# A change to a kernel

A Trainium2 kernel in Tile. Each change is traced through the code before it is run; then its result is given, and at the end why.

## The inputs

From the reference program:

~~~python
kernel_name = 'mk_conv_seq_d4_conv_nchw64_578b1a'
~~~

The reference program's inputs, by name, type and shape:

~~~text
x: float32 [4, 64, 64, 64]
L0_conv_dwh_w: float32 [64, 1, 3, 1]
L0_conv_dwh_b: float32 [64]
L0_conv_dww_w: float32 [64, 1, 1, 3]
L0_conv_dww_b: float32 [64]
L0_conv_conv_w: float32 [64, 64, 1, 1]
L0_conv_conv_b: float32 [64]
L0_conv_bn_g: float32 [64]
L0_conv_bn_b: float32 [64]
L0_conv_bn_m: float32 [64]
L0_conv_bn_v: float32 [64]
L0_conv_ln_g: float32 [64]
L0_conv_ln_b: float32 [64]
L0_conv_in_proj_w: float32 [256, 64]
L0_conv_convd_w: float32 [128, 1, 4]
L0_conv_convd_b: float32 [128]
L0_conv_x_proj_w: float32 [36, 128]
L0_conv_dt_proj_w: float32 [128, 4]
L0_conv_dt_proj_b: float32 [128]
L0_conv_A_log: float32 [128, 16]
L0_conv_Dp: float32 [128]
L0_conv_out_proj_w: float32 [64, 128]
L1_conv_hd_w: float32 [96, 64]
L1_conv_hm_in_w: float32 [384, 96]
L1_conv_hm_conv_w: float32 [192, 1, 4]
L1_conv_hm_conv_b: float32 [192]
L1_conv_hm_xproj_w: float32 [198, 192]
L1_conv_hm_dproj_w: float32 [192, 6]
L1_conv_hm_dproj_b: float32 [192]
L1_conv_hm_A_log: float32 [192, 96]
L1_conv_hm_D: float32 [192]
L1_conv_hm_out_w: float32 [96, 192]
L1_conv_hu_w: float32 [64, 96]
L1_conv_hn_gamma: float32 [64]
L1_conv_hn_beta: float32 [64]
L1_conv_hn_mean: float32 [64]
L1_conv_hn_var: float32 [64]
L1_conv_wd_w: float32 [96, 64]
L1_conv_wm_in_w: float32 [384, 96]
L1_conv_wm_conv_w: float32 [192, 1, 4]
L1_conv_wm_conv_b: float32 [192]
L1_conv_wm_xproj_w: float32 [198, 192]
L1_conv_wm_dproj_w: float32 [192, 6]
L1_conv_wm_dproj_b: float32 [192]
L1_conv_wm_A_log: float32 [192, 96]
L1_conv_wm_D: float32 [192]
L1_conv_wm_out_w: float32 [96, 192]
L1_conv_wu_w: float32 [64, 96]
L1_conv_wn_gamma: float32 [64]
L1_conv_wn_beta: float32 [64]
L1_conv_wn_mean: float32 [64]
L1_conv_wn_var: float32 [64]
L2_conv_w1: float32 [32, 64, 3, 3]
L2_conv_b1: float32 [32]
L2_conv_w2: float32 [9, 32, 1, 1]
L2_conv_b2: float32 [9]
L3_conv_in_proj_w: float32 [256, 64]
L3_conv_conv_w: float32 [128, 4]
L3_conv_conv_b: float32 [128]
L3_conv_x_proj_w: float32 [36, 128]
L3_conv_dt_proj_w: float32 [128, 4]
L3_conv_dt_proj_b: float32 [128]
L3_conv_A_log: float32 [128, 16]
L3_conv_D: float32 [128]
L3_conv_out_proj_w: float32 [64, 128]
L3_conv_proj_w: float32 [64, 64]
L3_conv_proj_b: float32 [64]
L3_conv_ln_g: float32 [64]
L3_conv_ln_b: float32 [64]
~~~

## The kernel

This version passes the check below. Parts that the changes do not touch are left out, as marked.

~~~python
import math
from collections import deque
from contextlib import ExitStack
import concourse.bass as bass
import concourse.tile as tile
from concourse import mybir
from concourse._compat import with_exitstack
from concourse.masks import make_identity
F32 = mybir.dt.float32
AF = mybir.ActivationFunctionType
ALU = mybir.AluOpType
AX = mybir.AxisListType
PSUM = bass.MemoryType.PSUM
# ... lines 14 to 16 left out
NB, C, H, W = 4, 64, 64, 64
HW = H * W
TOK = 512
NCH = HW // TOK
ROWS = TOK // W
DIN = 128
NST = 16
D1, N1 = 192, 96
DH = D1 // 2
QT = 256
QS = QT // 64
NQ = HW // QT
NTL = QT // 128
NT1 = HW // 128
NH = N1 // 2
GC = 48
UN = 8
NBK = N1 // UN
UC = 2 * D1
SPARE = 512 - UC
SHIFT = 18.0
LN_EPS = math.log(1e-6)
ATANH = (
    1.999999670871089,
    0.666760028445399,
# ... lines 42 to 56 stand in the diff
        nc = self.nc
        self.const = ctx.enter_context(tc.tile_pool(name="const", bufs=1))
        self.xp = ctx.enter_context(tc.tile_pool(name="xp", bufs=1))
        with tc.tile_pool(name="setup", bufs=1) as sp, tc.tile_pool(
# ... lines 61 to 68 stand in the diff
        )
    def ctile(self, shape, name):
        return self.const.tile(shape, F32, name=name, tag=name)
    def load(self, pool, name, shape):
        t = pool.tile(shape, F32, name=f"t_{name}", tag=f"t_{name}")
        self.nc.sync.dma_start(t, self.a[name])
        return t
    def rsqrt_eps(self, out, in_, eps, t):
        nc = self.nc
        nc.scalar.activation(out, in_, AF.Ln, bias=eps * 2.0**-46, scale=2.0**-46)
        nc.scalar.activation(out, out, AF.Exp, bias=self.unscale[0 : out.shape[0]], scale=-0.5)
# ... lines 80 to 108 stand in the diff
        for i in reversed(traced):
            if i.name == last.get("seen"):
                break
            new.append(i)
        for i in reversed(new):
            if i.engine in ENGINES:
                if i.engine in last:
                    self.tc.add_manual_dep(
                        i, last[i.engine].name,
                        mybir.DependencyInfo(
                            mybir.DependencyClass.NoSync, mybir.DependencyReason.DATA
                        ),
                        reason="in_order",
                    )
                last[i.engine] = i
        last["seen"] = traced[-1].name
    def mm(self, out, lhsT, rhs, start=True, stop=True):
        self.nc.tensor.matmul(out, lhsT=lhsT, rhs=rhs, start=start, stop=stop)
    def setup(self, sp, pp):
        nc = self.nc
        self.use_exp()
        self.unscale = self.ctile([128, 1], "unscale")
        nc.vector.memset(self.unscale, -23.0 * math.log(2.0))
        self.shift = self.ctile([128, 1], "shift")
        nc.vector.memset(self.shift, -SHIFT)
        self.ln_half = self.ctile([128, 1], "ln_half")
        nc.vector.memset(self.ln_half, -math.log(2.0))
        self.ln_eps = self.ctile([128, 1], "ln_eps")
        nc.vector.memset(self.ln_eps, LN_EPS)
        self.ident = ident = self.ctile([128, 128], "ident")
        make_identity(nc, ident)
        self.tri_in = ti = self.ctile([128, 128], "tri_in")
# ... lines 141 to 146 left out
        self.tri_after = ta = self.ctile([128, 128], "tri_after")
# ... lines 148 to 153 left out
        self.tri2 = t2 = self.ctile([128, 64], "tri2")
        nc.vector.tensor_tensor(t2, ti[:, 0:64], ti[:, 64:128], ALU.add)
# ... lines 156 to 159 left out
        nc.vector.tensor_tensor(
            m48, ident[0 : 64 + GC, 0:GC], ident[0 : 64 + GC, 64 : 64 + GC], ALU.add
        )
        self.mean64 = self.ctile([C, C], "mean64")
        nc.vector.memset(self.mean64, 1.0 / C)
        self.cen64 = self.ctile([C, C], "cen64")
        nc.vector.tensor_tensor(self.cen64, ident[0:C, 0:C], self.mean64, ALU.subtract)
        self.setup_l0(sp, pp)
        self.l1 = [self.setup_l1(sp, pp, d) for d in "wh"]
        self.l1_beta = self.ctile([C, 1], "l1_beta")
        nc.vector.tensor_tensor(self.l1_beta, self.l1[0]["beta"], self.l1[1]["beta"], ALU.add)
        self.l2_w1 = self.ctile([2 * C, 9, 32], "l2_w1")
        self.l2_b1 = self.ctile([C, 1], "l2_b1")
        self.l2_w2 = self.ctile([C, 2, 9], "l2_w2")
        nc.vector.memset(self.l2_w2, 0.0)
        self.l2_b2 = self.ctile([128, 9], "l2_b2")
        nc.sync.dma_start(self.l2_b2, self.a["l2_b2"].to_broadcast([128, 9]))
# ... lines 177 to 180 left out
        self.setup_l3(sp, pp)
    def bn_scale(self, out_s, out_b, g, b, m, v):
        nc = self.nc
        self.rsqrt_eps(out_s, v, 1e-5, out_b)
        nc.vector.scalar_tensor_tensor(out_s, out_s, -0.5, g, ALU.mult, ALU.mult)
        nc.vector.tensor_tensor(out_b, m, out_s, ALU.mult)
        nc.vector.tensor_tensor(out_b, b, out_b, ALU.subtract)
    def setup_mamba(self, sp, pp, n):
        nc = self.nc
        m = {}
        m["vec"] = vec = self.load(self.const, f"{n}_v128", [DIN, 7 + NST])
        m["A"] = A = self.ctile([DIN, NST], f"{n}_A")
        nc.scalar.activation(A, vec[:, 7:], AF.Exp)
        nc.vector.tensor_scalar(A, A, -1.0, None, ALU.mult)
        inx = self.load(sp, f"{n}_inx", [DIN, C])
        m["wk"] = wk = self.ctile([C, 4, DIN], f"{n}_wk")
        for k in range(4):
            wt = sp.tile([DIN, C], F32, name=f"{n}_wt{k}", tag="wt")
            nc.vector.tensor_scalar(wt, inx, vec[:, k : k + 1], None, ALU.mult)
            ps = pp.tile([128, 512], F32, name=f"{n}_pwk{k}", tag="ps")
            nc.tensor.transpose(ps[0:C, 0:DIN], wt, self.ident)
            nc.vector.tensor_copy(wk[:, k, :], ps[0:C, 0:DIN])
        m["wz"] = self.load(self.const, f"{n}_inz", [C, DIN])
        xdt = self.load(sp, f"{n}_xdt", [4, DIN])
        dtw = self.load(sp, f"{n}_dtw", [4, DIN])
        ps = pp.tile([128, 512], F32, name=f"{n}_pwdt", tag="ps")
# ... lines 207 to 213 stand in the diff
        nc = self.nc
        v = self.load(self.const, "l0_v64", [C, 15])
        col = lambda i: v[:, i : i + 1]
        cw = self.load(sp, "l0_conv", [C, C])
        taps = self.ctile([C, 5], "l0_taps")
        nc.vector.tensor_tensor(taps[:, 0:1], col(10), col(13), ALU.add)
        nc.vector.tensor_scalar(taps[:, 0:1], taps[:, 0:1], 1.0, None, ALU.add)
        for i, s in ((1, 9), (2, 11), (3, 12), (4, 14)):
            nc.vector.tensor_copy(taps[:, i : i + 1], col(s))
        self.l0_wt = self.ctile([C, 5, C], "l0_wt")
        for i in range(5):
            nc.vector.tensor_scalar(self.l0_wt[:, i, :], cw, taps[:, i : i + 1], None, ALU.mult)
        self.l0_s = self.ctile([C, 1], "l0_s")
        self.l0_b = self.ctile([C, 1], "l0_b")
        t = self.ctile([C, 2], "l0_t")
        nc.vector.tensor_tensor(t[:, 0:1], col(0), col(1), ALU.add)
        ps = pp.tile([128, 512], F32, name="l0_pb", tag="ps")
        self.mm(ps[0:C, 0:1], cw, t[:, 0:1])
        nc.vector.tensor_tensor(t[:, 1:2], ps[0:C, 0:1], col(2), ALU.add)
        nc.vector.tensor_tensor(t[:, 1:2], col(5), t[:, 1:2], ALU.subtract)
        self.bn_scale(self.l0_s, self.l0_b, col(3), col(4), t[:, 1:2], col(6))
        self.l0_g, self.l0_beta = self.ctile([C, 1], "l0_g"), col(8)
        nc.vector.tensor_scalar(self.l0_g, col(7), -0.5, None, ALU.mult)
        self.m0 = self.setup_mamba(sp, pp, "l0")
        self.l0_out = self.load(self.const, "l0_out", [DIN, C])
    def setup_l3(self, sp, pp):
        nc = self.nc
        v = self.load(self.const, "l3_v64", [C, 3])
        self.l3_g, self.l3_beta = self.ctile([C, 1], "l3_g"), v[:, 2:3]
        nc.vector.tensor_scalar(self.l3_g, v[:, 1:2], -0.5, None, ALU.mult)
        self.m3 = self.setup_mamba(sp, pp, "l3")
        nc.vector.memset(self.m3["state"], 0.0)
        ow = self.load(sp, "l3_out", [C, DIN])
        pw = self.load(sp, "l3_proj", [C, C])
        ps = pp.tile([128, 512], F32, name="l3_pp", tag="ps")
        self.mm(ps[:, 0:C], ow, pw)
        self.l3_p = self.ctile([DIN, C], "l3_p")
        nc.vector.tensor_copy(self.l3_p, ps[:, 0:C])
        mu = sp.tile([DIN, 1], F32, name="l3_mu")
        nc.vector.tensor_reduce(mu, self.l3_p, AX.X, ALU.add)
        nc.vector.tensor_scalar(mu, mu, 1.0 / C, None, ALU.mult)
        nc.vector.tensor_scalar(self.l3_p, self.l3_p, mu, None, ALU.subtract)
        ps = pp.tile([128, 512], F32, name="l3_pb", tag="ps")
        self.mm(ps[0:C, 0:1], self.cen64, v[:, 0:1])
        self.l3_pb = self.ctile([C, 1], "l3_pbc")
        nc.vector.tensor_copy(self.l3_pb, ps[0:C, 0:1])
        self.tail = self.ctile([C, 3], "tail")
        nc.vector.memset(self.tail, 0.0)
    def setup_l1(self, sp, pp, d):
# ... lines 263 to 266 left out
        ps = pp.tile([128, 512], F32, name=f"{n}_pin", tag="ps")
        P = slice(0, C) if d == "w" else slice(C, 2 * C)
        self.mm(ps[P, 0 : 2 * D1], hd, inw)
        w["wres"] = self.ctile([2 * C, D1], f"{n}_wres")[P]
        nc.vector.tensor_copy(w["wres"], ps[P, D1 : 2 * D1])
        cw = sp.tile([2 * C, 4, D1], F32, name=f"{n}_cw", tag="cw")[P]
        nc.sync.dma_start(cw, self.a[f"{n}_cw"].unsqueeze(0).to_broadcast([C, 4, D1]))
        w["wk"] = self.ctile([2 * C, 4, D1], f"{n}_wk")[P]
        for k in range(4):
            nc.vector.tensor_tensor(w["wk"][:, k, :], ps[P, 0:D1], cw[:, k, :], ALU.mult)
        w["cb"] = self.load(self.const, f"{n}_cb", [DH, 2])
        w["D"] = self.load(self.const, f"{n}_D", [DH, 2])
        xdt = self.load(sp, f"{n}_xdt", [6, D1])
        dtw = self.load(sp, f"{n}_dtw", [6, D1])
        w["wx"] = wx = self.ctile([DH, 2, D1], f"{n}_wx")
        for h in range(2):
            ps = pp.tile([128, 512], F32, name=f"{n}_pdt{h}", tag="ps")
            self.mm(ps[0:DH, 0:D1], xdt[:, h * DH : (h + 1) * DH], dtw)
            nc.vector.tensor_copy(wx[:, h, :], ps[0:DH, 0:D1])
        w["xbc"] = xbc = self.ctile([DH, 2, 2, N1 + 1], f"{n}_xbc")
        got = self.load(sp, f"{n}_xbc", [DH, 2, 2, N1])
        nc.vector.tensor_copy(xbc[:, :, :, 0:N1], got)
        nc.vector.tensor_copy(xbc[:, :, :, N1:], got[:, :, :, 0:1])
        w["dtb"] = self.ctile([128, D1], f"{n}_dtb")
        nc.sync.dma_start(w["dtb"], self.a[f"{n}_dtb"].to_broadcast([128, D1]))
        w["A"] = A = self.ctile([64 + GC, 2, N1], f"{n}_A")
        nc.vector.memset(A, 0.0)
        nc.sync.dma_start(A[0:GC], self.a[f"{n}_A"][0:GC])
        nc.sync.dma_start(A[64:], self.a[f"{n}_A"][GC:])
        nc.vector.tensor_scalar(A, A, -5.0, 5.0, ALU.max, ALU.min)
        nc.scalar.activation(A, A, AF.Exp)
        nc.vector.tensor_scalar(A, A, -1.0, -5.0, ALU.mult, ALU.max)
        bn = self.load(sp, f"{n}_bn", [C, 4])
        s = sp.tile([C, 1], F32, name=f"{n}_s", tag="s")
        w["beta"] = self.ctile([C, 1], f"{n}_beta")
        self.bn_scale(s, w["beta"], bn[:, 0:1], bn[:, 1:2], bn[:, 2:3], bn[:, 3:4])
        hu = self.load(sp, f"{n}_hu", [C, N1])
        nc.vector.tensor_scalar(hu, hu, s, None, ALU.mult)
        ps = pp.tile([128, 512], F32, name=f"{n}_phu", tag="ps")
        nc.tensor.transpose(ps[0:N1, 0:C], hu, self.ident[0:C, 0:C])
        huT = sp.tile([N1, C], F32, name=f"{n}_huT", tag="huT")
        nc.vector.tensor_copy(huT, ps[0:N1, 0:C])
        ow = self.load(sp, f"{n}_out", [N1, D1])
        w["wo"] = self.ctile([DH, 2, C], f"{n}_wo")
        for h in range(2):
            ps = pp.tile([128, 512], F32, name=f"{n}_pwo{h}", tag="ps")
# ... lines 313 to 486 stand in the diff
        nc.gpsimd.memset(x2[0:C], 0.0)
        with ExitStack() as ctx:
            p = {
                "A": ctx.enter_context(tc.tile_pool(name=f"b{b}_A", bufs=1)),
                "q": ctx.enter_context(tc.tile_pool(name=f"b{b}_q", bufs=2)),
                "u": ctx.enter_context(tc.tile_pool(name=f"b{b}_u", bufs=3)),
                "z": ctx.enter_context(tc.tile_pool(name=f"b{b}_z", bufs=2, space=PSUM)),
                "S": ctx.enter_context(tc.tile_pool(name=f"b{b}_S", bufs=1, space=PSUM)),
                "y": ctx.enter_context(tc.tile_pool(name=f"b{b}_y", bufs=1, space=PSUM)),
            }
            for d in range(2):
                self.scan1(b, d, p, x1, x2)
        return x2
    def scan1(self, b, d, p, x1, x2):
        nc, w = self.nc, self.l1[d]
        A3 = p["A"].tile([64 + GC, 2, N1 + 1, GC], F32, name=f"A3_{b}{d}", tag="A3")
        for x in range(2):
            for lo, hi in ((0, N1), (N1, N1 + 1)):
                shape = [64 + GC, hi - lo, GC]
                nc.vector.tensor_tensor(
                    A3[:, x, lo:hi],
                    w["A"][:, x, lo % N1 : lo % N1 + hi - lo].unsqueeze(2).to_broadcast(shape),
                    self.mask48.unsqueeze(1).to_broadcast(shape),
                    ALU.mult,
                )
        def tokens(q, k):
            i = q * QS
            return x1[d * C : (d + 1) * C, 3 + i : 3 + i + QS, k : k + W]
        def pre(q, cx):
            n = f"b{b}{d}_{q}"
            T = lambda shape, tag, **k: p["q"].tile(shape, F32, name=f"{n}_{tag}", tag=tag, **k)
            v = T([DH, 4, QT], "v", bufs=1)
            cx["us"] = us = T([DH, 4, QT], "us")
# ... lines 520 to 529 stand in the diff
            steps = []
            step = lambda me, *fs: steps.append((*(me or (None, None)), fs))
            STT = nc.vector.scalar_tensor_tensor
            half = lambda x: x.rearrange("p (b t) -> p b t", b=2)
            def conv(h):
                def mm(ps):
                    for i in range(2):
                        for k in range(4):
                            self.mm(
                                ps[0:DH, i, :], w["wk"][:, k, h * DH : (h + 1) * DH],
                                tokens(q, k)[:, 2 * i : 2 * i + 2], k == 0, k == 3,
                            )
                def ev(ps):
                    nc.vector.tensor_scalar(
                        half(v[:, h]), ps[0:DH], w["cb"][:, h : h + 1], None, ALU.add
                    )
                return mm, ev
            def res(h):
                def mm(ps):
                    for i in range(2):
                        self.mm(
                            ps[0:DH, i, :], w["wres"][:, h * DH : (h + 1) * DH],
                            tokens(q, 3)[:, 2 * i : 2 * i + 2],
                        )
                return mm, lambda ps: nc.vector.tensor_copy(half(v[:, 2 + h]), ps[0:DH])
            def dt(i):
                def mm(ps):
                    for j in range(2):
                        for h in range(2):
                            self.mm(
                                ps[:, j, 0:DH], us[:, h, i * 128 : (i + 1) * 128],
                                w["wx"][:, h, j * DH : (j + 1) * DH], h == 0, h == 1,
                            )
                def ev(ps):
                    nc.vector.tensor_tensor(
                        half(dv[:, i]), ps[:, :, 0:DH], half(w["dtb"]), ALU.add
                    )
                return mm, ev
            def bc(i, x):
                def mm(ps):
                    for s in range(2):
                        t0 = i * 128 + s * 64
                        for h in range(2):
                            self.mm(
                                ps[64 * s : 64 * s + 64, x, 0:N1], us[:, h, t0 : t0 + 64],
                                w["xbc"][:, h, x, s : s + N1].rearrange("p (i t) -> p t i", t=2),
                                h == 0, h == 1,
                            )
# ... lines 578 to 587 left out
                def mm(ps):
                    for h in range(2):
                        nc.tensor.transpose(
                            ps[:, h, 0:DH], us[:, h, i * 128 : (i + 1) * 128], self.ident[0:DH, 0:DH]
                        )
# ... lines 593 to 597 left out
            def after(i):
                def mm(ps):
                    for x in range(2):
                        for j in range(2):
                            c = (2 * x + j) * GC
                            self.mm(
                                ps[64 * j : 64 * j + 64, x, :], dl[:, i, c : c + 64], self.tri_after
                            )
                return mm, lambda ps: nc.vector.tensor_copy(cx["T"][i], ps[0 : 64 + GC])
            def gate(x):
                hs = slice(2 * x, 2 * x + 2)
                return (
                    lambda: nc.scalar.activation(us[:, hs], v[:, hs], AF.Sigmoid),
                    lambda: nc.vector.tensor_tensor(us[:, hs], v[:, hs], us[:, hs], ALU.mult),
                )
            def first():
                nc.gpsimd.memset(dl[:, :, D1:], 0.0)
                nc.scalar.activation(u, dv, AF.Abs)
                nc.scalar.activation(u, u, AF.Sigmoid, bias=self.ln_half, scale=-1.0)
                nc.scalar.activation(s2, u, AF.Square)
                nc.scalar.activation(po, u, AF.Square, scale=ATANH[3] ** 0.5)
# ... lines 619 to 642 left out
        def post(q, i, cx, yt):
# ... lines 644 to 650 left out
            def skip(ps):
                sl = slice(i * 128, (i + 1) * 128)
# ... lines 653 to 675 left out
            if i == NTL - 1:
                gate = lambda: nc.vector.tensor_tensor(yg, yg, us[:, 2:4], ALU.mult)
                steps += [(None, None, (gate,)), (out, into, ())]
            return steps
        def bank(k):
            return p["S"].tile([128, 2, 512], F32, name=f"b{b}{d}_u{k}_S", tag="S")
        def now(steps):
# ... lines 683 to 692 left out
        blocks, zs, S, ys = {}, {}, {}, {}
# ... lines 694 to 701 left out
        def expand(k):
# ... lines 703 to 705 left out
            P = slice(kb * UN // 2, (kb + 1) * UN // 2)
# ... lines 707 to 715 left out
            for s in range(2):
                for j in range(2):
                    rows, n0 = slice(64 * j, 64 * j + GC), kb * UN + s
# ... lines 719 to 751 left out
        def scan(k):
            t, bk, kb, u = where(k)
            e, _, tB, _ = blocks[bk]
            ps = S[k] = bank(k)
            for j in range(2):
                i = 2 * u + j
                for s, t in ((0, 0), (1, 0), (0, 1), (1, 1)):
                    rows, h = slice(64 * s, 64 * s + 64), t ^ s
                    self.mm(
                        ps[64 * h : 64 * h + 64, t, j * D1 : (j + 1) * D1], tB[rows, t, i, :],
                        e[rows, t, i, :],
                    )
# ... lines 764 to 767 left out
        def collect(k):
# ... lines 769 to 771 left out
            _, r, _, dC = blocks[bk]
            first, last = kb == 0 and u == 0, kb == NBK - 1 and u == 1
            if first:
                ys[t] = p["y"].tile([128, 2, 512], F32, name=f"{n}_y", tag="y")
            for j in range(2 * u, 2 * u + 2):
                for h, x in ((0, 0), (1, 0), (0, 1), (1, 1)):
                    rows, s = slice(64 * h, 64 * h + 64), x ^ h
# ... lines 779 to 803 left out
        last = {"seen": nc.cur_bb.bb.instructions[-1].name}
        for k in range(nu):
            q, at = divmod(k, per)
# ... lines 807 to 832 left out
        now([st for _, st in ways])
    def layer2(self, b, x2):
        nc, tc = self.nc, self.tc
        x3 = self.xp.tile([C, HW + 3], F32, name=f"x3_{b}", tag="xb")
        nc.gpsimd.tensor_copy(x3[:, 0:3], self.tail)
        nc.scalar.copy(x2[C:, 0 : H // 2 + 2, :], x2[0:C, H // 2 :, :])
        with ExitStack() as ctx:
            sp = ctx.enter_context(tc.tile_pool(name=f"c{b}_s", bufs=2))
            ps = ctx.enter_context(tc.tile_pool(name=f"c{b}_ps", bufs=4, space=PSUM))
            pb = ctx.enter_context(tc.tile_pool(name=f"c{b}_pb", bufs=4, space=PSUM))
            rows = lambda x: x.rearrange("p (r w) -> p r w", w=W)
            pick = sp.tile([18, 9, 2 * C], F32, name=f"pick{b}", tag="pick", bufs=1)
# ... lines 845 to 852 left out
            def weights(c):
                n = f"c{b}_{c}"
                p1 = ps.tile([128, TOK], F32, name=f"{n}_p1", tag="ps")
                for k in range(9):
                    for h in range(2):
                        P = slice(h * C, (h + 1) * C)
# ... lines 859 to 865 left out
                p2 = ps.tile([128, TOK], F32, name=f"{n}_p2", tag="ps")
# ... lines 867 to 872 left out
                st = sp.tile([128, 8], F32, name=f"{n}_st", tag="st")
                wide = st.unsqueeze(2).to_broadcast([128, 8, 9])
# ... lines 875 to 887 left out
                p3 = ps.tile([128, TOK], F32, name=f"{n}_p3", tag="ps")
# ... lines 889 to 896 left out
            def filtered(c, wT):
# ... lines 898 to 901 left out
                    pk = pb.tile([128, TOK], F32, name=f"{n}_pk{k}", tag="pb")
# ... lines 903 to 907 left out
                for h in range(2):
                    P = slice(h * C, (h + 1) * C)
                    t0 = 3 + c * TOK + h * HW // 2
# ... lines 911 to 986 left out
~~~

## The check

Each version is built for the chip and then run in the instruction-level simulator with its race detector on. The run must end, and the outputs must be finite and agree with the reference within bounds. A version can fail by a data race, a semaphore race, a deadlock, NaN or inf, wrong values, a read of memory that it has not written, or a refusal by the build. The simulator fills memory that was never written with NaN and refuses most reads of bytes that still belong to an earlier tile. Tile gives a tile its slot at its first write; tiles of one tag take their slots in the order in which the code first writes them, while other ready work may be reordered; a deadlock over slots is found when the kernel is built. The race detector takes semaphore waits and drains, with what follows from them, as order. Queue order serves between TensorE's matmuls and transposes, except in the row-tile case below; on another engine it does not order a compute instruction's write after an earlier compute instruction's read, whatever the distance. It also counts as data races, when nothing orders them, two engines on one PSUM bank and 32-partition quadrant, reads included; two matmuls from different row tiles of one tiling mode into one bank and quadrant; and two Pool instructions in which different Q7 cores both read or both write the same 16 partitions, the cores being counted from each operand's start partition. A wait on an engine's compute instruction covers its earlier compute instructions. Most reads of SBUF or PSUM bytes last written under another tensor's name are refused, padding included.

## Change 1, to the kernel above

~~~diff
--- before.py
+++ after.py
@@ -42,15 +42,6 @@
     0.3958946159878695,
     0.3422605061875253,
 )
-LOG1P = (
-    0.9999987483024597,
-    -0.4998696446418762,
-    0.3310944736003876,
-    -0.23503851890563965,
-    0.1492237150669098,
-    -0.0664016604423523,
-    0.014140978455543518,
-)
 class Net:
     def __init__(self, ctx, tc, a):
         self.tc, self.nc, self.a = tc, tc.nc, a
@@ -61,8 +52,12 @@
             name="setup_ps", bufs=2, space=PSUM
         ) as pp:
             self.setup(sp, pp)
+        self.use_exp()
+        self.mambas("a", 0, None, None)
         for b in range(NB):
-            self.image(b)
+            x2 = self.layer1(b, self.x1)
+            self.use_exp()
+            self.mambas(f"d{b}", b + 1, b, self.layer2(b, x2))
     def use_exp(self):
         self.tc.keep_in_program_order(
             self.nc.scalar.preload_act_table_set("natural_log_exp_and_others")
@@ -80,29 +75,6 @@
         nc.scalar.activation(t, out, AF.Square)
         nc.vector.scalar_tensor_tensor(t, in_, eps, t, ALU.add, ALU.mult)
         nc.vector.scalar_tensor_tensor(out, t, 3.0, out, ALU.subtract, ALU.mult)
-    def silu(self, out, v, t):
-        nc = self.nc
-        nc.scalar.activation(t, v, AF.Abs)
-        nc.scalar.activation(t, t, AF.Exp, scale=-1.0)
-        nc.scalar.activation(t, t, AF.Ln, bias=1.0)
-        nc.vector.scalar_tensor_tensor(t, v, 0.0, t, ALU.min, ALU.subtract)
-        nc.scalar.activation(t, t, AF.Exp)
-        nc.vector.tensor_tensor(out, v, t, ALU.mult)
-    def softplus_steps(self, out, v, u, p):
-        nc = self.nc
-        def first():
-            nc.scalar.activation(u, v, AF.Abs)
-            nc.scalar.activation(u, u, AF.Exp, scale=-1.0)
-        def second():
-            nc.vector.tensor_scalar(p, u, LOG1P[6], LOG1P[5], ALU.mult, ALU.add)
-            nc.vector.tensor_tensor(p, p, u, ALU.mult)
-            for c in LOG1P[4:1:-1]:
-                nc.vector.scalar_tensor_tensor(p, p, c, u, ALU.add, ALU.mult)
-        def third():
-            for c in LOG1P[1::-1]:
-                nc.vector.scalar_tensor_tensor(p, p, c, u, ALU.add, ALU.mult)
-            nc.vector.scalar_tensor_tensor(out, v, 0.0, p, ALU.max, ALU.add)
-        return [first, second, third]
     def in_order(self, last):
         traced = self.nc.cur_bb.bb.instructions
         new = []
@@ -207,7 +179,15 @@
         self.mm(ps[:, 0:DIN], xdt, dtw)
         m["wdt"] = self.ctile([DIN, DIN], f"{n}_wdt")
         nc.vector.tensor_copy(m["wdt"], ps[:, 0:DIN])
-        m["xbc"] = self.load(self.const, f"{n}_xbc", [DIN, 2 * NST])
+        xbc = self.load(sp, f"{n}_xbc", [DIN, 2 * NST])
+        m["x4"] = x4 = self.ctile([DIN, 4, 32], f"{n}_x4")
+        nc.vector.memset(x4, 0.0)
+        nc.vector.tensor_copy(
+            x4[:, :, 0 : NST // 2].rearrange("p (x t) j -> p x t j", t=2),
+            xbc.rearrange("p (x j t) -> p x t j", x=2, t=2),
+        )
+        m["D"] = self.ctile([DIN, DIN], f"{n}_D")
+        nc.vector.tensor_scalar(m["D"], self.ident, vec[:, 6:7], None, ALU.mult)
         m["state"] = self.ctile([DIN, NST], f"{n}_state")
         return m
     def setup_l0(self, sp, pp):
@@ -313,174 +293,296 @@
             self.mm(ps[0:DH, 0:C], ow[:, h * DH : (h + 1) * DH], huT)
             nc.vector.tensor_copy(w["wo"][:, h, :], ps[0:DH, 0:C])
         return w
-    def image(self, b):
-        self.use_exp()
-        x1 = self.layer0(b)
-        x2 = self.layer1(b, x1)
-        self.use_exp()
-        x3 = self.layer2(b, x2)
-        self.layer3(b, x3)
-    def mamba_pools(self, ctx, n):
-        tc = self.tc
-        p = {}
-        p["w"] = ctx.enter_context(tc.tile_pool(name=f"{n}_w", bufs=1))
-        p["s"] = ctx.enter_context(tc.tile_pool(name=f"{n}_s", bufs=2))
-        p["n"] = ctx.enter_context(tc.tile_pool(name=f"{n}_n", bufs=3))
-        p["bc"] = ctx.enter_context(tc.tile_pool(name=f"{n}_bc", bufs=4, space=PSUM))
-        p["ps"] = ctx.enter_context(tc.tile_pool(name=f"{n}_ps", bufs=4, space=PSUM))
-        return p
-    def mamba_bcast(self, p, m, n):
-        t = p["w"].tile([DIN, 2 * NST, DIN], F32, name=f"{n}_xb", tag="xb")
-        self.nc.vector.tensor_copy(t, m["xbc"].unsqueeze(2).to_broadcast([DIN, 2 * NST, DIN]))
-        return t
-    def mamba_front(self, p, m, src, n):
+    def mambas(self, n, b0, b3, x3):
+        nc, tc = self.nc, self.tc
+        with ExitStack() as ctx:
+            p = {}
+            for k, bufs in (("w", 1), ("s", 2), ("n", 2)):
+                p[k] = ctx.enter_context(tc.tile_pool(name=f"{n}_{k}", bufs=bufs))
+            p["ps"] = ctx.enter_context(tc.tile_pool(name=f"{n}_ps", bufs=1, space=PSUM))
+            jobs = self.layer3(b3, x3, p) if b3 is not None else []
+            if b0 < NB:
+                jobs += self.layer0(b0, p)
+            for _, f in jobs[0]["front"]:
+                f()
+            last = {"seen": nc.cur_bb.bb.instructions[-1].name}
+            sums = before = None
+            self.spread(p, jobs[0], 0, 0)
+            for job, after in zip(jobs, jobs[1:] + [None]):
+                places = [[] for _ in range(17)]
+                for at, f in after["front"] if after else ():
+                    places[at].append(f)
+                for at, f in before["post"] if before else ():
+                    late = before["m"] is self.m3 and after is not None and after["m"] is self.m0
+                    places[at + 5 if late and at > 1 else at].append(f)
+                sums = self.scan(p, job, after, places, sums, last)
+                before = job
+            sums()
+            for _, f in before["post"]:
+                f()
+            if b3 is not None and b0 == NB:
+                return
+            self.x1 = jobs[-1]["x1"]()
+    def spread(self, p, job, x, i):
+        ps = p["ps"].tile([DIN, 2, TOK], F32, name=f"{job['n']}_bc{x}{i}", tag=f"bc{x}")
+        for t in range(2):
+            r = 64 * x + 32 * t
+            pick = self.ident[r : r + 8, r + i : r + i + 1].to_broadcast([8, DIN])
+            self.mm(ps[:, t, :], pick, job["bc"][r : r + 8])
+        job["ps", x] = ps
+    def scan(self, p, job, after, places, sums, last):
+        nc, m, n = self.nc, job["m"], job["n"]
+        xc, dl, wx = job["xc"], job["dl"], job["wx"]
+        wide = wx.unsqueeze(1).to_broadcast([DIN, 2, TOK])
+        def decay(i):
+            a = p["n"].tile([DIN, 2, TOK], F32, name=f"{n}_a{i}", tag="a")
+            for t in range(2):
+                j = 2 * i + t
+                nc.scalar.activation(a[:, t, :], dl, AF.Exp, scale=m["A"][:, j : j + 1])
+            return a
+        a = decay(0)
+        for i in range(NST // 2):
+            T = lambda tag: p["n"].tile([DIN, 2, TOK], F32, name=f"{n}_{tag}{i}", tag=tag)
+            self.spread(p, job, 1, i)
+            if i == 1:
+                job["y"] = p["ps"].tile([DIN, TOK], F32, name=f"{n}_y", tag="y")
+                self.mm(job["y"], m["D"], xc, True, False)
+            if sums:
+                sums()
+            g, h, o = T("g"), T("h"), T("o")
+            nc.vector.tensor_tensor(g, job["ps", 0], wide, ALU.mult)
+            now, a = a, decay(i + 1) if i + 1 < NST // 2 else None
+            for f in places[2 * i]:
+                f()
+            for t in range(2):
+                st = m["state"][:, 2 * i + t : 2 * i + t + 1]
+                nc.vector.tensor_tensor_scan(
+                    h[:, t, :], now[:, t, :], g[:, t, :], st, ALU.mult, ALU.add
+                )
+            nc.gpsimd.tensor_copy(m["state"][:, 2 * i : 2 * i + 2], h[:, :, TOK - 1])
+            if i + 1 < NST // 2:
+                self.spread(p, job, 0, i + 1)
+            elif after:
+                self.spread(p, after, 0, 0)
+            for f in places[2 * i + 1]:
+                f()
+            nc.vector.tensor_tensor(o, job["ps", 1], h, ALU.mult)
+            def sums(i=i, o=o):
+                for t in range(2):
+                    self.mm(
+                        job["y"], self.ident, o[:, t, :], False, i == NST // 2 - 1 and t == 1
+                    )
+            if i == NST // 2 - 1:
+                for f in places[16]:
+                    f()
+            self.in_order(last)
+        return sums
+    def mamba_front(self, p, job, src, at):
+        nc, m, n = self.nc, job["m"], job["n"]
+        vec, t = m["vec"], {}
+        S = lambda tag, *k: p["s"].tile([DIN, *k, TOK], F32, name=f"{n}_{tag}", tag=tag)
+        P = lambda tag: p["ps"].tile([DIN, TOK], F32, name=f"{n}_{tag}", tag="ps")
+        act, STT = nc.scalar.activation, nc.vector.scalar_tensor_tensor
+        def conv():
+            t["pc"] = P("pc")
+            for k in range(4):
+                self.mm(t["pc"], m["wk"][:, k, :], src(k), k == 0, k == 3)
+        def conv_out():
+            t["v"] = S("v", 2)
+            act(t["v"][:, 0, :], t["pc"], AF.Identity, bias=vec[:, 4:5])
+        def gate():
+            t["pz"] = P("pz")
+            self.mm(t["pz"], m["wz"], src(3))
+            nc.scalar.copy(t["v"][:, 1, :], t["pz"])
+        def silu1():
+            t["t"] = S("t", 2)
+            act(t["t"], t["v"], AF.Abs)
+            act(t["t"], t["t"], AF.Exp, scale=-1.0)
+            act(t["t"], t["t"], AF.Ln, bias=1.0)
+        def silu2():
+            STT(t["t"], t["v"], 0.0, t["t"], ALU.min, ALU.subtract)
+            act(t["t"], t["t"], AF.Exp)
+        def silu3():
+            s = S("sl", 2)
+            nc.vector.tensor_tensor(s, t["v"], t["t"], ALU.mult)
+            job["xc"], job["sz"] = s[:, 0, :], s[:, 1, :]
+            t["pd"] = P("pd")
+            self.mm(t["pd"], m["wdt"], job["xc"])
+        def soft1():
+            t["dv"], t["u"], t["q"] = S("dv"), S("u"), S("q")
+            act(t["dv"], t["pd"], AF.Identity, bias=vec[:, 5:6])
+            act(t["u"], t["dv"], AF.Abs)
+            act(t["u"], t["u"], AF.Exp, scale=-1.0)
+            act(t["q"], t["u"], AF.Ln, bias=2.0)
+            act(t["q"], t["q"], AF.Exp, scale=-1.0)
+        def rows():
+            pr = P("pr")
+            self.mm(pr, m["x4"].rearrange("p r j -> p (r j)"), job["xc"])
+            job["bc"] = S("bc")
+            nc.scalar.copy(job["bc"], pr)
+        def soft2():
+            nc.vector.tensor_tensor(t["q"], t["u"], t["q"], ALU.mult)
+            job["dl"] = S("dl")
+            act(t["u"], t["q"], AF.Square)
+            act(job["dl"], t["q"], AF.Square, scale=ATANH[3] ** 0.5)
+        def soft3():
+            dl = job["dl"]
+            for c, f in ((ATANH[2], t["u"]), (ATANH[1], t["u"]), (ATANH[0], t["q"])):
+                STT(dl, dl, c, f, ALU.add, ALU.mult)
+            STT(dl, t["dv"], 0.0, dl, ALU.max, ALU.add)
+            job["wx"] = S("wx")
+            nc.vector.tensor_tensor(job["wx"], dl, job["xc"], ALU.mult)
+        return list(
+            zip(at, (conv, conv_out, gate, silu1, silu2, silu3, soft1, rows, soft2, soft3))
+        )
+    def norm(self, p, n, t, bias, scale, at):
         nc = self.nc
-        vec = m["vec"]
-        pc = p["ps"].tile([DIN, TOK], F32, name=f"{n}_pc", tag="ps")
-        for k in range(4):
-            self.mm(pc, m["wk"][:, k, :], src(k), k == 0, k == 3)
-        v = p["s"].tile([DIN, 2, TOK], F32, name=f"{n}_v", tag="v")
-        nc.scalar.activation(v[:, 0, :], pc, AF.Identity, bias=vec[:, 4:5])
-        pz = p["ps"].tile([DIN, TOK], F32, name=f"{n}_pz", tag="ps")
-        self.mm(pz, m["wz"], src(3))
-        nc.scalar.copy(v[:, 1, :], pz)
-        t = p["s"].tile([DIN, 2, TOK], F32, name=f"{n}_t", tag="t")
-        s = p["s"].tile([DIN, 2, TOK], F32, name=f"{n}_sl", tag="sl")
-        self.silu(s, v, t)
-        xc, sz = s[:, 0, :], s[:, 1, :]
-        pd = p["ps"].tile([DIN, TOK], F32, name=f"{n}_pd", tag="ps")
-        self.mm(pd, m["wdt"], xc)
-        dv = p["s"].tile([DIN, TOK], F32, name=f"{n}_dv", tag="dv")
-        nc.vector.tensor_scalar(dv, pd, vec[:, 5:6], None, ALU.add)
-        u = p["s"].tile([DIN, TOK], F32, name=f"{n}_u", tag="u")
-        q = p["s"].tile([DIN, TOK], F32, name=f"{n}_q", tag="q")
-        dl = p["s"].tile([DIN, TOK], F32, name=f"{n}_dl", tag="dl")
-        for step in self.softplus_steps(dl, dv, u, q):
-            step()
-        wx = p["s"].tile([DIN, TOK], F32, name=f"{n}_wx", tag="wx")
-        nc.vector.tensor_tensor(wx, dl, xc, ALU.mult)
-        return xc, dl, wx, sz
-    def mamba_scan(self, p, m, xb, f, n):
-        nc = self.nc
-        xc, dl, wx, sz = f
-        y = p["s"].tile([DIN, TOK], F32, name=f"{n}_y", tag="y")
-        nc.gpsimd.tensor_scalar(y, xc, m["vec"][:, 6:7], None, ALU.mult)
-        for i in range(NST):
-            pb = p["bc"].tile([DIN, TOK], F32, name=f"{n}_pb{i}", tag="bc")
-            self.mm(pb, xb[:, i, :], xc)
-            pq = p["bc"].tile([DIN, TOK], F32, name=f"{n}_pq{i}", tag="bc")
-            self.mm(pq, xb[:, NST + i, :], xc)
-            a = p["n"].tile([DIN, TOK], F32, name=f"{n}_a{i}", tag="a")
-            nc.scalar.activation(a, dl, AF.Exp, scale=m["A"][:, i : i + 1])
-            g = p["n"].tile([DIN, TOK], F32, name=f"{n}_g{i}", tag="g")
-            nc.vector.tensor_tensor(g, pb, wx, ALU.mult)
-            h = p["n"].tile([DIN, TOK], F32, name=f"{n}_h{i}", tag="h")
-            st = m["state"][:, i : i + 1]
-            nc.vector.tensor_tensor_scan(h, a, g, st, ALU.mult, ALU.add)
-            nc.gpsimd.tensor_copy(st, h[:, TOK - 1 : TOK])
-            o = p["n"].tile([DIN, TOK], F32, name=f"{n}_o{i}", tag="o")
-            nc.vector.tensor_tensor(o, pq, h, ALU.mult)
-            nc.gpsimd.tensor_tensor(y, y, o, ALU.add)
-        yz = p["s"].tile([DIN, TOK], F32, name=f"{n}_yz", tag="yz")
-        nc.vector.tensor_tensor(yz, y, sz, ALU.mult)
-        return yz
-    def layer0(self, b):
+        def root():
+            t["st"] = p["s"].tile([C, TOK], F32, name=f"{n}_st", tag="st")
+            nc.scalar.activation(
+                t["sq"], t["pv"], AF.Ln, bias=1e-5 * 2.0**-46, scale=2.0**-46
+            )
+            nc.scalar.activation(t["sq"], t["sq"], AF.Exp, bias=self.unscale[0:C], scale=-0.5)
+            nc.scalar.activation(t["st"], t["sq"], AF.Square)
+        def newton():
+            STT = nc.vector.scalar_tensor_tensor
+            STT(t["st"], t["pv"], 1e-5, t["st"], ALU.add, ALU.mult)
+            STT(t["sq"], t["st"], 3.0, t["sq"], ALU.subtract, ALU.mult)
+            if bias is None:
+                nc.vector.tensor_tensor(t["sq"], t["x"], t["sq"], ALU.mult)
+            else:
+                STT(t["sq"], t["x"], bias, t["sq"], ALU.add, ALU.mult)
+        return list(zip(at, (root, newton)))
+    def layer0(self, b, p):
         nc = self.nc
         xin = self.xp.tile([C, H + 2, W + 2], F32, name=f"xin{b}", tag="xa")
         nc.gpsimd.memset(xin, 0.0)
         for r in range(0, H, 16):
             nc.sync.dma_start(xin[:, 1 + r : 17 + r, 1 : W + 1], self.a["x"][b, :, r : r + 16, :])
-        x1 = self.xp.tile([2 * C, H + 3, W + 3], F32, name=f"x1_{b}", tag="xb")
-        nc.gpsimd.memset(x1, 0.0)
+        hn = p["w"].tile([C, HW + 3], F32, name=f"hn{b}", tag="hn")
+        nc.gpsimd.memset(hn[:, 0:3], 0.0)
         nc.vector.memset(self.m0["state"], 0.0)
-        with ExitStack() as ctx:
-            p = self.mamba_pools(ctx, f"a{b}")
-            xb = self.mamba_bcast(p, self.m0, f"a{b}")
-            hn = p["w"].tile([C, HW + 3], F32, name=f"hn{b}", tag="hn")
-            nc.gpsimd.memset(hn[:, 0:3], 0.0)
-            def front(c):
-                n = f"a{b}_{c}"
-                r0 = c * ROWS
-                ps = p["ps"].tile([128, TOK], F32, name=f"{n}_px", tag="ps")
-                for i, (dy, dx) in enumerate(((1, 1), (0, 1), (2, 1), (1, 0), (1, 2))):
-                    self.mm(
-                        ps[0:C], self.l0_wt[:, i, :],
-                        xin[:, r0 + dy : r0 + dy + ROWS, dx : dx + W], i == 0, i == 4,
-                    )
-                seq = p["s"].tile([C, TOK], F32, name=f"{n}_seq", tag="seq")
-                nc.scalar.activation(seq, ps[0:C], AF.Relu, bias=self.l0_b, scale=self.l0_s)
-                pm = p["ps"].tile([128, TOK], F32, name=f"{n}_pm", tag="ps")
-                self.mm(pm[0:C], self.cen64, seq)
-                sq = p["s"].tile([C, TOK], F32, name=f"{n}_sq", tag="sq")
-                nc.scalar.activation(sq, pm[0:C], AF.Square)
-                pv = p["ps"].tile([128, TOK], F32, name=f"{n}_pv", tag="ps")
-                self.mm(pv[0:C], self.mean64, sq)
-                t = p["s"].tile([C, TOK], F32, name=f"{n}_st", tag="st")
-                self.rsqrt_eps(sq, pv[0:C], 1e-5, t)
-                nc.vector.tensor_tensor(sq, pm[0:C], sq, ALU.mult)
-                t0 = c * TOK
-                nc.vector.tensor_scalar(
-                    hn[:, 3 + t0 : 3 + t0 + TOK], sq, self.l0_g, self.l0_beta, ALU.mult, ALU.add
-                )
-                f = self.mamba_front(p, self.m0, lambda k: hn[:, t0 + k : t0 + k + TOK], n)
-                return seq, f
-            nxt = front(0)
-            for c in range(NCH):
-                seq, f = nxt
-                if c + 1 < NCH:
-                    nxt = front(c + 1)
-                yz = self.mamba_scan(p, self.m0, xb, f, f"a{b}_{c}")
-                po = p["ps"].tile([128, TOK], F32, name=f"a{b}_{c}_po", tag="ps")
-                self.mm(po[0:C], self.l0_out, yz)
-                r0 = 3 + c * ROWS
+        kept = []
+        def x1():
+            if not kept:
+                x = self.xp.tile([2 * C, H + 3, W + 3], F32, name=f"x1_{b}", tag="xb")
+                nc.gpsimd.memset(x[:, 0:3, :], 0.0)
+                nc.gpsimd.memset(x[:, 3:, 0:3], 0.0)
+                kept.append(x)
+            return kept[0]
+        def chunk(c):
+            n = f"a{b}_{c}"
+            r0, t0 = c * ROWS, c * TOK
+            t = {}
+            job = {"m": self.m0, "n": n, "x1": x1}
+            S = lambda tag: p["s"].tile([C, TOK], F32, name=f"{n}_{tag}", tag=tag)
+            P = lambda name, tag: p["ps"].tile([128, TOK], F32, name=f"{n}_{name}", tag=tag)[0:C]
+            taps = ((0, 1, 1), (1, 0, 1), (2, 2, 1), (3, 1, 0), (4, 1, 2))
+            def cross(part):
+                def f():
+                    if part == 0:
+                        t["px"] = P("px", "ps")
+                    for i, dr, dc in taps[3 * part : 3 * part + 3]:
+                        self.mm(
+                            t["px"], self.l0_wt[:, i, :],
+                            xin[:, r0 + dr : r0 + dr + ROWS, dc : dc + W], i == 0, i == 4,
+                        )
+                return f
+            def relu():
+                job["seq"] = S("seq")
+                nc.scalar.activation(
+                    job["seq"], t["px"], AF.Relu, bias=self.l0_b, scale=self.l0_s
+                )
+                t["x"] = P("pm", "pl")
+                self.mm(t["x"], self.cen64, job["seq"])
+            def square():
+                t["sq"] = S("sq")
+                nc.scalar.activation(t["sq"], t["x"], AF.Square)
+                t["pv"] = P("pv", "pv")
+                self.mm(t["pv"], self.mean64, t["sq"])
+            def scaled():
+                nc.scalar.activation(
+                    hn[:, 3 + t0 : 3 + t0 + TOK], t["sq"], AF.Identity,
+                    bias=self.l0_beta, scale=self.l0_g,
+                )
+            (_, root), (_, newton) = self.norm(p, n, t, None, None, (0, 0))
+            job["front"] = [
+                (0, cross(0)), (1, cross(1)), (2, relu), (3, square), (4, root), (5, newton),
+                (5, scaled),
+            ] + self.mamba_front(
+                p, job, lambda k: hn[:, t0 + k : t0 + k + TOK], (6, 7, 8, 8, 10, 11, 12, 13, 14, 15)
+            )
+            def out1():
+                t["yz"] = p["s"].tile([DIN, TOK], F32, name=f"{n}_yz", tag="yz")
+                nc.vector.tensor_tensor(t["yz"], job["y"], job["sz"], ALU.mult)
+            def out2():
+                t["po"] = P("po", "ps")
+                self.mm(t["po"], self.l0_out, t["yz"])
+            def out3():
+                here = x1()[0:C, 3 + r0 : 3 + r0 + ROWS, 3 : 3 + W]
                 nc.vector.tensor_tensor(
-                    x1[0:C, r0 : r0 + ROWS, 3 : 3 + W],
-                    po[0:C].rearrange("p (r w) -> p r w", w=W),
-                    seq.rearrange("p (r w) -> p r w", w=W),
-                    ALU.add,
+                    here, t["po"].rearrange("p (r w) -> p r w", w=W),
+                    job["seq"].rearrange("p (r w) -> p r w", w=W), ALU.add,
                 )
                 nc.gpsimd.tensor_copy(
-                    x1[C:, 3 : 3 + W, r0 : r0 + ROWS],
-                    x1[0:C, r0 : r0 + ROWS, 3 : 3 + W].rearrange("p r w -> p w r"),
-                )
-        return x1
-    def layer3(self, b, x3):
+                    x1()[C:, 3 : 3 + W, 3 + r0 : 3 + r0 + ROWS], here.rearrange("p r w -> p w r")
+                )
+            job["post"] = [(1, out1), (2, out2), (4, out3)]
+            return job
+        return [chunk(c) for c in range(NCH)]
+    def layer3(self, b, x3, p):
         nc = self.nc
-        with ExitStack() as ctx:
-            p = self.mamba_pools(ctx, f"d{b}")
-            xb = self.mamba_bcast(p, self.m3, f"d{b}")
-            def front(c):
-                t0 = c * TOK
-                return self.mamba_front(
-                    p, self.m3, lambda k: x3[:, t0 + k : t0 + k + TOK], f"d{b}_{c}"
-                )
-            nxt = front(0)
-            for c in range(NCH):
-                f = nxt
-                if c + 1 < NCH:
-                    nxt = front(c + 1)
-                n = f"d{b}_{c}"
-                yz = self.mamba_scan(p, self.m3, xb, f, n)
-                po = p["ps"].tile([128, TOK], F32, name=f"{n}_po", tag="ps")
-                self.mm(po[0:C], self.l3_p, yz)
-                sq = p["s"].tile([C, TOK], F32, name=f"{n}_sq", tag="sq")
-                nc.scalar.activation(sq, po[0:C], AF.Square, bias=self.l3_pb)
-                pv = p["ps"].tile([128, TOK], F32, name=f"{n}_pv", tag="ps")
-                self.mm(pv[0:C], self.mean64, sq)
-                t = p["s"].tile([C, TOK], F32, name=f"{n}_st", tag="st")
-                self.rsqrt_eps(sq, pv[0:C], 1e-5, t)
+        def chunk(c):
+            n = f"d{b}_{c}"
+            t0 = c * TOK
+            t = {}
+            job = {"m": self.m3, "n": n}
+            S = lambda tag: p["s"].tile([C, TOK], F32, name=f"{n}_{tag}", tag=tag)
+            P = lambda name, tag: p["ps"].tile([128, TOK], F32, name=f"{n}_{name}", tag=tag)[0:C]
+            job["front"] = self.mamba_front(
+                p, job, lambda k: x3[:, t0 + k : t0 + k + TOK], (4, 5, 6, 6, 8, 9, 10, 11, 12, 13)
+            )
+            def out1():
+                t["yz"] = p["s"].tile([DIN, TOK], F32, name=f"{n}_yz", tag="yz")
+                nc.vector.tensor_tensor(t["yz"], job["y"], job["sz"], ALU.mult)
+            def out2():
+                t["x"] = P("po", "pl")
+                self.mm(t["x"], self.l3_p, t["yz"])
+            def square():
+                t["sq"] = S("sq")
+                nc.scalar.activation(t["sq"], t["x"], AF.Square, bias=self.l3_pb)
+            def mean():
+                t["pv"] = P("pv", "pv")
+                self.mm(t["pv"], self.mean64, t["sq"])
+            def silu1():
+                t["so"] = S("so")
+                nc.scalar.activation(
+                    t["sq"], t["sq"], AF.Identity, bias=self.l3_beta, scale=self.l3_g
+                )
+                nc.scalar.activation(t["st"], t["sq"], AF.Abs)
+                nc.scalar.activation(t["st"], t["st"], AF.Exp, scale=-1.0)
+                nc.scalar.activation(t["st"], t["st"], AF.Ln, bias=1.0)
+            def silu2():
                 nc.vector.scalar_tensor_tensor(
-                    sq, po[0:C], self.l3_pb, sq, ALU.add, ALU.mult
-                )
-                nc.vector.tensor_scalar(sq, sq, self.l3_g, self.l3_beta, ALU.mult, ALU.add)
-                o = p["s"].tile([C, TOK], F32, name=f"{n}_so", tag="so")
-                self.silu(o, sq, t)
-                t0 = c * TOK
+                    t["st"], t["sq"], 0.0, t["st"], ALU.min, ALU.subtract
+                )
+                nc.scalar.activation(t["st"], t["st"], AF.Exp)
+            def silu3():
+                o = t["so"]
+                nc.vector.tensor_tensor(o, t["sq"], t["st"], ALU.mult)
                 nc.gpsimd.tensor_tensor(o, o, x3[:, 3 + t0 : 3 + t0 + TOK], ALU.add)
                 nc.sync.dma_start(
                     self.a["out"][b].rearrange("c h w -> c (h w)")[:, t0 : t0 + TOK], o
                 )
-            nc.gpsimd.tensor_copy(self.tail, x3[:, HW : HW + 3])
+                if c == NCH - 1:
+                    nc.gpsimd.tensor_copy(self.tail, x3[:, HW : HW + 3])
+            job["post"] = [
+                (1, out1), (2, out2), (3, square), (4, mean),
+                *self.norm(p, n, t, self.l3_pb, None, (5, 7)),
+                (7, silu1), (9, silu2), (11, silu3),
+            ]
+            return job
+        return [chunk(c) for c in range(NCH)]
     def layer1(self, b, x1):
         nc, tc = self.nc, self.tc
         x2 = self.xp.tile([2 * C, H + 2, W + 2], F32, name=f"x2_{b}", tag="xa")
@@ -520,10 +622,9 @@
             cx["yg"] = T([DH, 2, QT], "yg", bufs=1)
             dv = T([128, NTL, D1], "dv", bufs=1)
             u = T([128, NTL, D1], "du", bufs=1)
-            s2 = T([128, NTL, D1], "ds", bufs=1)
             po = T([128, NTL, D1], "dp", bufs=1)
             dl = T([128, NTL, D1 + 16], "dl")
-            d0 = dl[:, :, 0:D1]
+            d0 = s2 = dl[:, :, 0:D1]
             cx["w"] = wt = T([128, NTL, D1], "wt")
             cx["BC"] = BC = T([128, NTL, 5, NH], "BC")
             cx["T"] = [T([64 + GC, 2, 128], "T", bufs=2 * NTL) for _ in range(NTL)]
~~~

### Trace

**Step 1. The diff, hunk by hunk.**
- `LOG1P` removed; softplus will use `ATANH`.
- `__init__`: `image` is replaced by `mambas("a", 0, ...)`, then per image `layer1`, `use_exp`, `layer2`, `mambas(f"d{b}", b + 1, ...)`.
- `silu` and `softplus_steps` removed.
- `setup_mamba`: `x4` [128,4,32] and the diagonal `D` [128,128] added; `xbc` moves to the setup pool.
- `mambas`, `spread`, `scan`, `mamba_front`, `norm`: pools `w` (1), `s` (2), `n` (2) and PSUM `ps` (1); PSUM tags `bc0`, `bc1`, `y`, `ps`, `pl`, `pv`; `in_order` after each scan pair.
- `layer0`, `layer3`: return jobs with `front` and `post` lists; `x1` in tag `xb` is made lazily.
- `scan1`: `s2` becomes a view of `dl`.

**Step 2. `x4` and the pick matmuls.** `x4` is zeroed, then for row group r = 2x+t its columns 0..7 take states 2j+t. The `rows` matmul therefore puts state 2i+t of half x at partition 64x+32t+i. `spread` takes `r = 64 * x + 32 * t` and `ident[r : r + 8, r + i : r + i + 1]`, which selects row i. For x=1, t=1, i=7 the slice is partitions 96..103, column 103, which is right. Do two row tiles meet in one bank? Each t writes `ps[:, t, :]`, a 2 KiB bank of its own, and each x has its own tag, so row tiles 0, 32, 64 and 96 go to four banks.

**Step 3. PSUM.** `bc0` 2, `bc1` 2, `y` 1, `ps` 1, `pl` 1, `pv` 1 make 8 banks with `bufs=1`, exactly full. `layer2` is evaluated as an argument, so its pools have closed.

**Step 4. The accumulator `y`.** The matmul with `m["D"]` runs at i=1 with start True. `sums` for i=0 follows it in the same trip; for i=7 it runs in the next job's trip 0. `out1` at place 1, also trip 0, reads the old `y` before the next job writes its own at i=1. One slot suffices.

**Step 5. Softplus.** q = u/(2+u), from Ln with bias 2.0 and Exp with scale -1. Then `dl` = A3·q², (dl+A2)q², (dl+A1)q², (dl+A0)q, an odd series for 2·atanh(q), which is log(1+u). The values fit.

**Step 6. Names in job order.** `spread(p, after, 0, 0)` runs in trip 7 after place 14; `rows` at place 13 has set `bc`. `wx` is set at place 15, before the next scan reads it. Late posts reach 11+5 = 16, and `places` has 17 lists.

**Step 7. `xb`.** Is `x3` alive when the next `x1` is first written? The last `x3` read is `silu3` of d7 at place 16 of a0's scan. `x1()` is first called by a0's `out3`, in a1's scan. The memsets plus the eight chunks cover `x1`.

**Step 8. Tag `ps`.** In a layer 0 scan, `px` is filled at places 0 and 1. At place 2 the fronts come first in the list: `relu` reads `px`, then `out2` writes `po`. `out3` at 4 reads it, and `pc` comes at 6. Each use ends before the next in code order.

**Step 9. Tags with two buffers that live long.** `sl` of job c is written at place 11 of scan c-1 and last read by `out1`, place 1 of scan c+1. Job c+2 writes its `sl` at place 11 of scan c+1, afterwards. Two slots are enough.

Does the same hold for `seq`? `S = lambda tag: p["s"].tile(...)` gives `seq` two slots. Its writer is `relu`, front place 2, which for job c runs in scan c-1. Its last reader is `out3`, `job["post"] = [(1, out1), (2, out2), (4, out3)]`, place 4 of scan c+1.

First trips of `mambas("a", ...)`:
- Before the scans: a0's front writes `seq` of a0, slot 0.
- Scan a0, place 2: a1's `relu` writes `seq` of a1, slot 1. `before` is None, so no `out3` runs.
- Scan a1, trip 1, place 2: a2's `relu` asks for a third `seq`. a0's is still to be read by a0's `out3`, at place 4 in trip 2. a1's is read later still, in scan a2.

So a2's `relu` needs slot 0, whose release depends on all accessors of a0's `seq`, `out3` included.

**Step 10. Can `out3` run first?** `out3` reads `t["po"]`, written by `out2`'s matmul. In `places[2]` the front was appended first, so `relu` with `self.mm(t["x"], self.cen64, job["seq"])` precedes `out2` in the code. `in_order` links each traced instruction to the previous one on its engine through `add_manual_dep`, provided the engine is in `ENGINES`, whose definition is not printed. With TensorE in it, the cycle is: a2's ScalarE Relu waits for slot 0; slot 0 waits for VectorE `out3`; `out3` waits for `po`; the `po` matmul stands behind the `cen64` matmul; that one needs the Relu's result.

A second chain avoids that list. `po` and `px` share the one-slot tag `ps`, and first writes follow code order. a2's `px` took the slot at place 0 and is released only after the Relu reads it. `po` cannot get the slot before the Relu, and the Relu cannot run before `out3`, which needs `po`. This closes the cycle through slots alone.

**Step 11. Is it an escape that `seq` might share fewer lives elsewhere?** Layer 3 jobs do not use `seq`, so the pattern comes only at a2, but the `a` phase has eight such jobs and runs first. No `bufs=` override stands on the call.

**Step 12. Remaining places.** In the `n` pool, `a` of i+1 is made while `a` of i is live, and `o` lives one trip on: two slots suffice. `sq` and `st` end inside one scan. SBUF for `s` is about 68 KiB, `n` 32, `hn` 16, and `xp` 35, with constants of some tens, so no overflow shows. In `scan1`, the overlap of `s2` with `d0` depends on lines left out.

**Step 13. Weighing.** The slot cycle on `seq` is certain on every schedule, and it is met while the kernel is being built, ahead of any simulated value. The expected failure is a deadlock at a2's `relu` in the first `a` phase.

Verdict before the run: it deadlocks (chance of passing: 4 in 100).

### Result

The version deadlocked.

~~~text
DeadlockException: Deadlock detected!
Tile x2_0_2233 (needed by I-2234, InstMemset from kernel.py::589) is waiting for a slot of tag 'xa' of pool 'xp' (bufs=1); all of that tag's slots are held by xin0_425.
Tile a0_2_seq_761 (needed by I-762, InstActivation from kernel.py::493) is waiting for a slot of tag 'seq' of pool 'a_s' (bufs=2); all of that tag's slots are held by a0_0_seq_440, a0_1_seq_541.
Tile x3_0_52286 (needed by I-52287, InstTensorCopy from kernel.py::938) is waiting for a slot of tag 'xb' of pool 'xp' (bufs=1); all of that tag's slots are held by x1_0_794.
If the tiles on a line above must be live at the same time, raise bufs= for their tag or give some of them another tag.
  line 1084, in kernel: with tile.TileContext(nc) as tc:
~~~

## Trying a fix

Steps 9 and 10 found it: the message's a0_2_seq_761 wants a slot of `seq` while a0_0_seq_440 and a0_1_seq_541 hold both. The `xa` and `xb` lines merely follow. Three lives overlap, so this tag needs a third slot; the printed mamba tags need none.

~~~diff
--- before.py
+++ after.py
@@ -490,5 +490,7 @@
                 return f
             def relu():
-                job["seq"] = S("seq")
+                job["seq"] = p["s"].tile(
+                    [C, TOK], F32, name=f"{n}_seq", tag="seq", bufs=3
+                )
                 nc.scalar.activation(
                     job["seq"], t["px"], AF.Relu, bias=self.l0_b, scale=self.l0_s
~~~

With three slots a2's `relu` writes at once, and a3's `relu`, one scan later, follows a0's `out3` in code order. The cost is 2 KiB per partition on top of roughly 190, by the printed shapes. `sl`, `bc`, `sq` and the PSUM tags recount cleanly in code order. What remains open is a race or a value fault that the deadlock hid, perhaps through `s2` sharing `dl` across left-out lines. Chance of passing: 83 in 100.

The patched version passed the check.

The pass confirms that a third `seq` slot ends the deadlock, and that the waits on `xa` and `xb` went with it. It does not show which link held `po` back, and the patched version was not run on a chip. The patch cures the fault and keeps the pipelining; it gives up 2 KiB per partition. The printed code shows no other tag to mend.

## Why change 1 failed

The deciding rule is Tile's: a tile takes its slot at its first write, tiles of one tag in code order, and a slot comes free only after the last use of the tile that holds it. Where more tiles of a tag are live at once in code order than it has slots, the next tile's first write waits for a last use that stands later in the code. The build deadlocks if that use in turn waits, directly or through other work, on that first write, as `out3` does here; otherwise the write is only delayed.

Before the change two slots were enough. `layer0` called `front(c + 1)` ahead of the scan of c and read `seq` of c in that same iteration, before the next call of `front`.

On a chip. The build stops while the instructions are being ordered, so no program exists and nothing reaches a chip.

The trace in hindsight. The forecast was right, and for the right cause. Step 9 decided it by running the first scans of tag `seq`, and step 10 supplied the return path.

Step 11 has one false phrase, "the pattern comes only at a2": a2 is the first such request, and a3 to a7 would meet the same count. The bank sum of 8, the 68 KiB and the 32 KiB recount correctly.

Step 10's first chain leaned on the unprinted `ENGINES`; its `px` chain needs only printed lines. The message settles the `seq` holders. The patched version shows that no other fault in this change fails the check, the overlap of `s2` with `d0` that step 12 left open included.

To carry over. When a change pipelines jobs over several scans, count for each tag the jobs between its first write and its last read, including late `post` steps, and compare that with `bufs`; where the count is larger, ask whether the last read that must free the slot waits on the new tile's first write. Here `seq` lived across three scans with two slots.
